# A change to a kernel

A Trainium2 kernel in raw Bass. Each change is traced through the code before it is run; then its result is given, and at the end why.

## The inputs

From the reference program:

~~~python
kernel_name = 'mk_gnn_resnorm_d2_gnn_r8_f34a00'
~~~

The reference program's inputs, by name, type and shape:

~~~text
x: float32 [3125, 1024]
src: int32 [50000]
dst: int32 [50000]
L0_gnn_W: float32 [1024, 1024]
L0_gnn_att_src: float32 [4, 256]
L0_gnn_att_dst: float32 [4, 256]
L0_gnn_bias: float32 [1024]
L1_gnn_rms_w: float32 [1024]
L1_gnn_W_down: float32 [1024, 256]
L1_gnn_Wl: float32 [256, 256]
L1_gnn_Wr: float32 [256, 256]
L1_gnn_att: float32 [4, 64]
L1_gnn_W_up: float32 [256, 1024]
~~~

## The kernel

This version passes the check below. Parts that the changes do not touch are left out, as marked.

~~~python
import concourse.bass as bass
from concourse import mybir
from contextlib import ExitStack
F32 = mybir.dt.float32
I32 = mybir.dt.int32
BF16 = mybir.dt.bfloat16
ALU = mybir.AluOpType
ACT = mybir.ActivationFunctionType
AX = mybir.AxisListType
P = 128
N, E, D, H, C = 3125, 50000, 1024, 4, 256
HID = 256
HD = HID // H
KD = D // P
KH = HID // P
NT = -(-N // P)
# ... lines 17 to 20 left out
NC = -(-E // P)
# ... lines 22 to 24 left out
U = 4
LOWT = BF16
WN = 64
NW = -(-N // WN)
NWP = 2 * NT
T = -(-(NC + NW - 1) // (2 * U)) * 2 * U
MISS = 4096.0
TB = T // NB
NG = T // U
NGC = -(-NC // U)
RINGC = 64
GU = 5
NU = NG // GU
LAG = 3
# ... lines 39 to 44 stand in the diff
BIG = 1e30
SLOPE = 0.2
# ... lines 47 to 52 left out
XLW = HID + H
XRW = HID + 2 * H
HS = HD + 2
def wait(eng, sem, value):
    if not isinstance(value, int) or value > 0:
        eng.wait_ge(sem, value)
class Chain:
    def __init__(self, eng, sem, per=0, base=0):
        self.eng, self.sem, self.per, self.base, self.k = eng, sem, per, base, 0
# ... lines 62 to 68 left out
def pipelined(eng, n, stages, ahead=4, ring=2, unroll=1, stops=()):
    last = n + max(lag for lag, _ in stages)
    first = ahead + -ahead % ring
    body = ring * unroll
    count = max(0, (n - first) // body)
    def turns(v0, v1):
        for v in range(v0, min(v1, last)):
            for lag, f in stages:
                t = v - lag
                if 0 <= t < n:
                    f(t, t % ring, t // ring)
    turns(0, first)
    at, end = first, first + count * body
    for stop, act in [*stops, (end, None)]:
        assert at <= stop <= end and (stop - first) % body == 0
        if stop > at:
            with eng.Fori(0, (stop - at) // body) as i:
                for par in range(body):
                    for lag, f in stages:
                        c = at + par - lag
                        f(body * i + c, c % ring, unroll * i + c // ring)
        at = stop
        if act:
            act()
    turns(end, last)
def bc(ap, shape):
    return ap.to_broadcast(shape)
class StepTiles:
    def __init__(self, eng, dtab, name, steps=U, tiles=NT):
        self.eng, self.dtab, self.steps, self.tiles = eng, dtab, steps, tiles
        self.regs = [eng.alloc_register(f"{name}_d{j}") for j in range(steps)]
    def load(self, g):
        self.eng.reg_load(self.regs, self.dtab[0:1, bass.ds(g * self.steps, self.steps)])
        return [self.eng.snap(r, min_val=0, max_val=self.tiles - 1) for r in self.regs]
class PoolGather:
    def __init__(self, pool, rows, bound):
        self.pool, self.bound, self.rows = pool, bound, rows
        pool.reg_mov(bound, rows - 1)
    def wait(self, sem, value):
        if isinstance(value, int) and value <= 0:
            return
        self.pool.wait_ge(sem, value)
        self.pool.reg_alu(self.bound, self.bound, self.rows - 1, ALU.min)
    def rows_of(self, out, table, idx):
        return self.pool.indirect_dma_start(out, None, table, bass.IndirectOffsetOnAxis(ap=idx, axis=0),
                                            bounds_check=self.bound, oob_is_err=False)
ROW = E // 125
EC = -(-E // P)
# ... lines 117 to 119 left out
def order_edges(nc, sem, psum, dst, src, dst_t, src_t, bound, load_weights, arena,
                constants):
    assert KEY_BLOCKS * KEYS == E and ROW * 125 == E
    with ExitStack() as ph:
        def sb(name, shape, dt=F32):
            return ph.enter_context(nc.sbuf_tensor("order_" + name, shape, dt))
# ... lines 126 to 136 left out
        edge = sb("edge", [P, EC])
# ... lines 138 to 245 left out
def gnn_kernel(nc, x, src, dst, w0, att_s, att_d, bias, rms_w, w_down, wl, wr, att1, w_up, out):
    dst_t = nc.dram_tensor("dst_ordered", (E,), I32, kind="Internal").ap()
    src_t = nc.dram_tensor("src_ordered", (E,), I32, kind="Internal").ap()
    edge_t = nc.dram_tensor("edge_table", (T, 4 * P), F32, kind="Internal").ap()
    local_t = nc.dram_tensor("local_dst", (T, P), BF16, kind="Internal").ap()
    low_t = nc.dram_tensor("src_low", (T, P), BF16, kind="Internal").ap()
# ... lines 252 to 258 stand in the diff
        return top.enter_context(nc.semaphore(name))
    setup_sems = []
# ... lines 261 to 266 stand in the diff
        ident = keep("ident", [P, P])
        iotar = keep("iotar", [P, P])
        pidx = keep("pidx", [P, 1])
        ldst = keep("ldst", [P, T])
        wdst = keep("wdst", [P, T])
        isrc = keep("isrc", [P, T], I32)
# ... lines 273 to 275 left out
        dtab, wtab, ctab, tick = tabs[0:1, :], tabs[32:33, :], tabs[64:65, :], tabs[96:97, :]
# ... lines 277 to 285 left out
        front = top.enter_context(ExitStack())
        w_sb = front.enter_context(nc.sbuf_tensor("w0_sb", [P, KD, D], F32))
        ga = front.enter_context(nc.sbuf_tensor("ga", [P, NGC * U, H], F32))
        nt0 = front.enter_context(nc.sbuf_tensor("nt0", [P, NT, PARTS, 2 * H], BF16))
        as0 = front.enter_context(nc.sbuf_tensor("as0", [P, NT, PARTS, H], BF16))
        chi = front.enter_context(nc.sbuf_tensor("chi", [P, NPICK, U], F32))
        xT_all = acc[:].rearrange("p t (k n) -> p t k n", k=KD)
        bound = nc.gpsimd.alloc_register("row_bound")
        psum = top.enter_context(nc.psum_tensor("banks", [P, 8, 512], F32))
# ... lines 295 to 300 stand in the diff
            gather = PoolGather(pool, N, bound)
            for p in turns:
                if p >= 2:
# ... lines 304 to 313 stand in the diff
                return ph.enter_context(nc.sbuf_tensor(name, shape, dt))
            w9f = w9[:].rearrange("p t n -> p (t n)")
            atts, attd = w9f[:, 0:D], w9f[:, D:2 * D]
            NJ = 4
            junk = w9f[:, 2 * D:2 * D + NJ * C].rearrange("p (j n) -> p j n", j=NJ)
            NPAIR = -(-NT // 2)
            GROUPS, COLS = 4, 32
            QUADS = [range(q, min(q + GROUPS, NPAIR)) for q in range(0, NPAIR, GROUPS)]
# ... lines 322 to 382 left out
            s_lt = setup_sem("s_ltst")
# ... lines 384 to 391 left out
            s_at = setup_sem("s_at")
            s_all = setup_sem("s_all")
            s_as = setup_sem("s_as")
            s_low = setup_sem("s_low")
            s_lowst = setup_sem("s_lowst")
            def load_weights(sp):
                sp.dma_start(atts, att_s.rearrange("h c -> (h c)").partition_broadcast(P)).then_inc(s_att, 16)
                sp.dma_start(attd, att_d.rearrange("h c -> (h c)").partition_broadcast(P)).then_inc(s_att, 16)
                for k in range(KD):
                    sp.dma_start(w_sb[:, k, :], w0[k * P:(k + 1) * P, :]).then_inc(s_w[k >= W_FIRST], 16)
# ... lines 402 to 723 left out
        rows = w_sb[:].rearrange("p (g j) n -> p g j n", g=2)
        with ExitStack() as ph:
            def sb(name, shape, dt=F32):
                return ph.enter_context(nc.sbuf_tensor(name, shape, dt))
            xp_st = sb("xp_st", [P, 2, D])
            bias_bc = sb("bias_bc", [P, D])
            lt = sb("lt_bc", [P, GU, U, P], BF16)
            onehot_t = sb("onehot_t", [P, 2, U, P], BF16)
# ... lines 732 to 739 left out
            KEPT = 12
# ... lines 741 to 765 stand in the diff
                with eng.Fori(1, PICK_UNITS // 2) as pair:
# ... lines 767 to 770 left out
            with nc.Block() as block:
# ... lines 772 to 775 left out
                def _(sp):
                    sp.dma_start(bias_bc[:], bias.partition_broadcast(P)).then_inc(s_bias, 16)
# ... lines 778 to 832 left out
                def _(pe):
                    tiles = StepTiles(pe, dtab, "p1")
# ... lines 835 to 928 left out
                def _(dve):
# ... lines 930 to 933 left out
                    def onehots(g, i, s, m):
                        dve.wait_ge(s_lt[i], 16 * m + 16)
                        wait(dve, s_pg, g - 1)
                        nc.vector.tensor_scalar(onehot_t[:, s].rearrange("p j e -> p (j e)"),
                                                lt[:, i].rearrange("p j e -> p (j e)"), pidx[:], None,
                                                ALU.is_equal).then_inc(s_ot, 1)
# ... lines 940 to 1089 left out
                    last.then_inc(s_xe, 1)
                    scan.end(link.k)
        with ExitStack() as ph:
            def sb(name, shape, dt=F32):
# ... lines 1094 to 1099 stand in the diff
            s_o = sem("p2_o")
            s_pa = sem("p2_pa")
            s_mm = sem("p2_mm")
            s_acc = sem("p2_acc")
            with nc.Block() as block:
                @block.gpsimd
                def _(pool):
                    nc.gpsimd.memset(acc[:, NU:NT, :], 0.0).then_inc(s_zero, 1)
                    gather = PoolGather(pool, N, bound)
                    for i in range(2):
                        gather.wait(s_xs[i], 16 * ((NT - 1) // 2))
                    gather.wait(s_last_xp, 32)
                    for i in range(T):
                        g, j = i // U, i % U
                        if i == 2 * U:
                            gather.wait(s_clr, 1)
                        gather.wait(s_mm, i - 3 * U + 1)
                        gather.rows_of(slots[g % 3][:, j, :], xp_t, isrc[:, i:i + 1]).then_inc(s_r[g % 3][j], 16)
                @block.scalar
                def _(act):
                    def weights(g, s, m):
                        s = s % 2
                        act.wait_ge(s_o, g + 1)
                        for j in range(U):
                            wait(act, s_mm, (g - 2) * U + j + 1)
                            for h in range(H):
                                last = nc.scalar.activation(wone[:, s, j, h, :], onehot[:, s, j, :], ACT.Copy,
                                                            scale=w9[:, bass.ds(g * U + j, 1), h:h + 1].rearrange("p a b -> p (a b)"))
# ... lines 1128 to 1149 left out
                def _(dve):
                    tiles = StepTiles(dve, wtab, "p2", U, NW)
# ... lines 1152 to 1184 left out
        with ExitStack() as ph:
            def sb(name, shape, dt=F32):
                return ph.enter_context(nc.sbuf_tensor(name, shape, dt))
            zn = sb("zn", [P, NT, W9])
            wd = sb("wd", [P, KD, HID])
            rmsw = sb("rmsw", [P, KD])
            wlr = sb("wlr", [P, KH, 2 * XLW])
            att_bc = sb("att_bc", [P, HID])
# ... lines 1193 to 1196 left out
            eps = sb("eps", [P, 2])
            xpt = sb("xpt", [P, 3, D])
            xin = sb("xin5", [P, 3, D])
            g0 = w9[:].rearrange("p t n -> p (t n)")[:, 0:3 * D].rearrange("p (s n) -> p s n", s=3)
            y = sb("y", [P, 3, D])
            xT = sb("xT5", [P, 2, KD, P])
            st = sb("st5", [P, 2, 12])
            mv = sb("mv", [P, 2, 2])
            mark = sb("mark5", [P, 1])
            sd = sb("sd", [P, 2])
            rs = sb("rs", [P, 2, 2])
            ss = sb("ss", [P, 2])
            sr = sb("sr", [P, 2])
            rr = sb("rr", [P, 2])
            hd = sb("hd", [P, 2, HID])
            hT = sb("hT", [P, 2, KH, P])
            xls = sb("xls", [P, 2, XLW])
            tmp2 = sb("tmp52", [P, HID])
            relu_part = sb("relu_part", [P, H])
# ... lines 1216 to 1235 stand in the diff
                    def store_x1(t, s, m):
                        s2, m2, s3, m3 = slots(s, m)
                        order.wait(S["x1"], t + 1)
                        pool.dma_start(x1_t[bass.ds(t * P, P), :], y[:, s3, :]).then_inc(s_x1s[s3], 16)
                    def store_xl(t, s, m):
                        s2, m2, s3, m3 = slots(s, m)
                        order.wait(S["sf"], t + 1)
                        pool.dma_start(xl_t[bass.ds(t * P, P), :], xls[:, s2, 0:XLW]).then_inc(s_xls[s2], 16)
                    pipelined(pool, NT, [(3, store_x1), (6, store_xl)], AHEAD, 6)
                @block.sync
                def _(sp):
                    def load_sums(t, s, m):
                        s2, m2, s3, m3 = slots(s, m)
                        wait(sp, S["mv"], t - 2)
# ... lines 1250 to 1252 left out
                                             accw[WN * a:WN * (a + 1), bass.ds(2 * t + b, 1), :]
                                             .rearrange("p a n -> p (a n)")).then_inc(s_g[s3], 16)
# ... lines 1255 to 1277 stand in the diff
                    for s in range(2):
# ... lines 1279 to 1287 stand in the diff
                            last = nc.scalar.activation(
                                g0[:, s3, h * C:(h + 1) * C], g0[:, s3, h * C:(h + 1) * C], ACT.Copy,
                                scale=rz[:, bass.ds(t, 1), h:h + 1].rearrange("p a n -> p (a n)"))
                        last.then_inc(S["y0"], 1)
                    def deviation(t, s, m):
                        s2, m2, s3, m3 = slots(s, m)
                        act.wait_ge(S["mv"], t + 1)
                        nc.scalar.activation(sd[:, s2:s2 + 1], mv[:, s2, 1:2], ACT.Sqrt, bias=eps[:, 0:1])                          .then_inc(S["sd"], 1)
                    def normalise(t, s, m):
                        s2, m2, s3, m3 = slots(s, m)
                        act.wait_ge(S["rs"], t + 1)
                        nc.scalar.activation(y[:, s3, :], y[:, s3, :], ACT.Identity, bias=rs[:, s2, 1:2],
                                             scale=rs[:, s2, 0:1]).then_inc(S["x1"], 1)
                        act.wait_ge(S["E"], t + 1)
# ... lines 1302 to 1307 stand in the diff
                                             psum[:, 2 * s2:2 * s2 + 2].rearrange("p a b -> p (a b)"),
                                             ACT.Copy).then_inc(S["xT"], 1)
                    def take_hT(t, s, m):
                        s2, m2, s3, m3 = slots(s, m)
                        act.wait_ge(S["ht"], t + 1)
                        wait(act, S["lr"], t - 1)
                        nc.scalar.activation(hT[:, s2].rearrange("p k n -> p (k n)"), psum[:, 5, 0:HID],
                                             ACT.Copy).then_inc(S["hT"], 1)
                    def take_xlr(t, s, m):
                        s2, m2, s3, m3 = slots(s, m)
                        act.wait_ge(S["lr"], t + 1)
                        wait(act, S["sf"], t - 1)
                        wait(act, s_xls[s2], 16 * m2)
                        nc.scalar.activation(xls[:, s2, :], psum[:, 6, 0:XLW], ACT.Copy).then_inc(S["xlr"], 1)
                        nc.scalar.activation(xr[:, bass.ds(t, 1), 0:XLW].rearrange("p a n -> p (a n)"),
                                             psum[:, 7, 0:XLW], ACT.Copy).then_inc(S["xlr"], 1)
                    pipelined(act, NT, [(5, take_hT), (6, take_xlr), (3, normalise), (3, take_xT), (2, deviation),
                                        (0, divide)], AHEAD, 6)
                @block.tensor
                def _(pe):
                    for b in range(2):
                        last = nc.tensor.matmul(psum[WN * b:WN * (b + 1), 0, 0:NT * W9], ident[:, 0:WN],
# ... lines 1330 to 1336 stand in the diff
                        wait(pe, S["xT"], t - 1)
                        for k in range(KD):
                            last = nc.tensor.transpose(psum[:, 2 * s2 + k // 4, (k % 4) * P:(k % 4 + 1) * P],
                                                       y[:, s3, k * P:(k + 1) * P], ident[:])
                        last.then_inc(S["tr"], 1)
# ... lines 1342 to 1347 stand in the diff
                                                    start=(k == 0), stop=(k == KD - 1))
                        last.then_inc(S["hp"], 1)
                    def transposes_h(t, s, m):
                        s2, m2, s3, m3 = slots(s, m)
                        pe.wait_ge(S["hd"], t + 1)
                        wait(pe, S["hT"], t)
                        for k in range(KH):
                            last = nc.tensor.transpose(psum[:, 5, k * P:(k + 1) * P], hd[:, s2, k * P:(k + 1) * P], ident[:])
                        last.then_inc(S["ht"], 1)
                    def left_right(t, s, m):
                        s2, m2, s3, m3 = slots(s, m)
                        pe.wait_ge(S["hT"], t + 1)
                        if isinstance(t, int) and t == 0:
                            pe.wait_ge(S["wd"], 2)
                        wait(pe, S["xlr"], 2 * t)
# ... lines 1363 to 1367 left out
                        last.then_inc(S["lr"], 1)
                    pipelined(pe, NT, [(5, transposes_h), (4, down), (3, transposes), (5, left_right)], AHEAD, 6)
                @block.vector
                def _(dve):
                    sums = Chain(dve, sem("n_zc"))
                    dve.wait_ge(S["zt"], 1)
                    sums(nc.vector.tensor_copy(zn[:].rearrange("p t n -> p (t n)"), psum[:, 0, 0:NT * W9]))
# ... lines 1375 to 1387 stand in the diff
                        for k in range(KH):
                            for i in range(2):
                                for h in range(H):
                                    n = (k * 2 + i) * H + h
                                    w_cols = i * XLW + h * HD
# ... lines 1393 to 1396 left out
                        last.then_inc(S["wd"], 1)
                    def combine(t, s, m):
# ... lines 1399 to 1418 left out
                    def factors(t, s, m):
# ... lines 1420 to 1423 left out
                        nc.vector.tensor_scalar(rs[:, s2, 1:2], mv[:, s2, 0:1], rs[:, s2, 0:1], -1.0, ALU.mult, ALU.mult)                            .then_inc(S["rs"], 1)
                        nc.vector.tensor_scalar(ss[:, s2:s2 + 1], mv[:, s2, 1:2], rs[:, s2, 0:1], rs[:, s2, 0:1],
                                                ALU.mult, ALU.mult).then_inc(S["E"], 1)
                    def rms(t, s, m):
# ... lines 1428 to 1430 left out
                    def scale_h(t, s, m):
# ... lines 1432 to 1435 left out
                        nc.vector.tensor_scalar(hd[:, s2, :], psum[:, 4, 0:HID], rr[:, s2:s2 + 1], None, ALU.mult)                            .then_inc(S["hd"], 1)
                    linkS = Chain(dve, sem("n_sfc"), 3)
                    def self_logit(t, s, m):
# ... lines 1439 to 1441 left out
                        dve.wait_ge(S["xlr"], 2 * t + 2)
                        wait(dve, S["sf"], t)
                        linkS(nc.vector.tensor_tensor(tmp2[:], xls[:, s2, 0:HID], xrt[:, 0:HID], ALU.add))
                        nc.vector.tensor_tensor(both[:], xls[:, s2, HID:XLW], xrt[:, HID:XLW], ALU.add)
                        linkS(nc.vector.scalar_tensor_tensor(out=tmp2[:], in0=tmp2[:], scalar=0.0, in1=att_relu[:],
                                                             op0=ALU.max, op1=ALU.mult))
# ... lines 1448 to 1454 stand in the diff
        scan_buf = scan_rows.enter_context(nc.sbuf_tensor("scan_buf", [P, 4 * SCAN], F32))
        v, sv, fw, bw = (scan_buf[0:TB, i * SCAN:(i + 1) * SCAN].rearrange("p (b h e) -> p b h e", b=NB, h=H) for i in range(4))
# ... lines 1457 to 1459 left out
        with ExitStack() as ph:
            def sb(name, shape, dt=F32):
                return ph.enter_context(nc.sbuf_tensor(name, shape, dt))
# ... lines 1463 to 1475 stand in the diff
            s_fetched, s_ot, s_pg, s_pr, s_sc, s_pd, s_pt, s_lg = (
                sem("q_" + n) for n in "fetched ot pg pr sc pd pt lg".split())
            PE_STOPS = [n + 3 + -(n + 3) % 4 for n in block_end]
            OLDEST = (NW - 1) // U
            with nc.Block() as block:
                @block.gpsimd
                def _(pool):
                    gather = PoolGather(pool, N, bound)
                    for g in range(NGC + 2):
                        if g >= 2:
                            gather.wait(s_r[g % 2], 64 * (g // 2))
                            gather.wait(s_fetched, g - 2)
                            nc.gpsimd.memset(tick[:, g - 2:g - 1], 0).then_inc(s_fetched, 1)
                        if g < NGC:
                            old = g - RINGC // U
                            if old >= 0:
                                gather.wait(s_xe[(old + OLDEST) % 4], 64 * ((old + OLDEST) // 4 + 1))
                                gather.wait(s_pg, old + OLDEST + 1)
                            for c in range(g * U, (g + 1) * U):
# ... lines 1495 to 1557 stand in the diff
                        for j in range(U):
                            nc.tensor.matmul(psum[:, 4 * s2 + j, 0:XRW], onehot_t[:, s2, j, :],
                                             xr[:, bass.ds(ds[j], 1), :].rearrange("p a n -> p (a n)"),
                                             start=True, stop=False)
                        pe.wait_ge(s_fetched, done)
# ... lines 1563 to 1566 left out
                        last.then_inc(s_pg, 1)
                    def transpose_logits(b):
                        pe.wait_ge(s_lg, block_end[b])
# ... lines 1570 to 1576 left out
                        pe.wait_ge(scan["sv"], scan.base["sv"] + b + 1)
                    pipelined(pe, NG, [(0, group)], 12, unroll=2,
# ... lines 1579 to 1593 stand in the diff
                        nc.vector.scalar_tensor_tensor(out=prod[:, s], in0=psum[:, 4 * s:4 * s + 4, 0:HID], scalar=0.0,
                                                       in1=bc(att_relu[:].unsqueeze(1), [P, U, HID]),
# ... lines 1596 to 1598 left out
                                                op=ALU.add, axis=AX.X).then_inc(s_pt, 1)
# ... lines 1600 to 1605 stand in the diff
                        nc.vector.tensor_tensor(v[:, b].rearrange("p (k h) e -> p k h e", k=2),
# ... lines 1607 to 1616 left out
                    def join(b):
# ... lines 1618 to 1629 stand in the diff
        wu = accf[:, SUMS0 + 2 * SUMS:][:, 0:KH * D].rearrange("p (k n) -> p k n", k=KH)
        xl_in = accf[:, 0:NWP * P].rearrange("p (w n) -> p w n", n=P)
        x1_in = accf[:, NT * D - 2 * D:].rearrange("p (s n) -> p s n", s=2)
        assert SUMS0 + 2 * SUMS + KH * D <= NT * D - 2 * D
        s_last = [sem("f_" + n) for n in ("wu", "xl")]
        s_x1 = [sem(f"f_x1{i}") for i in range(2)]
        with ExitStack() as ph:
            def sb(name, shape, dt=F32):
# ... lines 1638 to 1644 stand in the diff
                             xe_t.rearrange("(g a) p n -> g a p n", a=2)[bass.ds(g, 1)]
# ... lines 1646 to 1669 left out
            with nc.Block() as block:
                @block.sync
                def _(sp):
                    def load(g, s, m):
                        if isinstance(g, int) and g < FIRST:
                            return
                        wait(sp, s_ma, (g - 2) * U2)
                        wait(sp, s_mp, g - 2)
                        load_rows(sp, g, s)
# ... lines 1679 to 1693 left out
                def _(act):
                    def weights(g, s, m):
# ... lines 1696 to 1701 left out
                        for j in range(U2):
                            for h in range(POOL_HEADS, H):
                                last = nc.scalar.activation(
                                    msg[:, s, j, h, 0:HD], rows[:, r, j, h * HD:(h + 1) * HD], ACT.Copy,
                                    scale=w9[:, bass.ds(g * U2 + j, 1), h:h + 1].rearrange("p a b -> p (a b)"))
# ... lines 1707 to 1759 left out
        with ExitStack() as ph:
            def sb(name, shape, dt=F32):
                return ph.enter_context(nc.sbuf_tensor(name, shape, dt))
# ... lines 1763 to 1775 left out
            F = {n: sem("f_" + n) for n in "z eps zc own_w own_e own g tr gT up s mv sd D rs o".split()}
# ... lines 1777 to 1914 left out
def weigh_edges(nc, scan, tag, psum, w9, ident, isfirst, rs_f, rs_b, lead, pen, any_f, any_b, sums,
                first_rows, buffers, early, s_vd):
    with ExitStack() as ph:
        def sb(name, shape, dt=F32):
            return ph.enter_context(nc.sbuf_tensor(f"{tag}_{name}", shape, dt))
# ... lines 1920 to 2032 left out
def kernel(**inputs):
# ... lines 2034 to 2039 left out
    for name in _INS:
        a = np.ascontiguousarray(inputs[name])
        arrays["in_" + name] = a
        args.append(nc.dram_tensor("in_" + name, a.shape, mybir.dt.from_np(a.dtype), kind="ExternalInput").ap())
# ... lines 2044 to 2047 left out
~~~

## The check

Each version is built for the chip and then run in the instruction-level simulator with its race detector on. The run must end, and the outputs must be finite and agree with the reference within bounds. A version can fail by a data race, a semaphore race, a deadlock, NaN or inf, wrong values, a read of memory that it has not written, or a refusal by the build. The simulator fills memory that was never written with NaN and refuses most reads of bytes that still belong to an earlier tile. The race detector takes semaphore waits and drains, with what follows from them, as order. Queue order serves between TensorE's matmuls and transposes, except in the row-tile case below; on another engine it does not order a compute instruction's write after an earlier compute instruction's read, whatever the distance. It also counts as data races, when nothing orders them, two engines on one PSUM bank and 32-partition quadrant, reads included; two matmuls from different row tiles of one tiling mode into one bank and quadrant; and two Pool instructions in which different Q7 cores both read or both write the same 16 partitions, the cores being counted from each operand's start partition. A wait on an engine's compute instruction covers its earlier compute instructions. Most reads of SBUF or PSUM bytes last written under another tensor's name are refused, padding included.

## Change 1, to the kernel above

~~~diff
--- before.py
+++ after.py
@@ -39,6 +39,7 @@
 PICKS = (2, 4)
 PICK_UNITS = NGC // GU
 PICKED = [q for q in range(PICK_UNITS * GU) if q % GU in PICKS]
+APART = 256
 FETCHED = [q for q in range(NGC) if q not in PICKED]
 NPICK = len(PICKED)
 NO_DST = 8191
@@ -252,7 +253,7 @@
     as_t = nc.dram_tensor("a_src_table", (NP, H), F32, kind="Internal").ap()
     xp_t = nc.dram_tensor("xp_table", ((NT - 1) * P + WN, D), F32, kind="Internal").ap()
     x1_t = nc.dram_tensor("x1_table", (NP, D), F32, kind="Internal").ap()
-    xe_t = nc.dram_tensor("edge_rows", (NG, P, U * XLW), F32, kind="Internal").ap()
+    xe_t = nc.dram_tensor("edge_rows", (NG, P, U * HID), F32, kind="Internal").ap()
     xl_t = nc.dram_tensor("xl_table", (NP, XLW), F32, kind="Internal").ap()
     top = ExitStack()
     def sem(name):
@@ -261,6 +262,10 @@
     def setup_sem(name):
         setup_sems.append(nc.alloc_semaphore(name=name))
         return setup_sems[-1]
+    first_sems = []
+    def first_sem(name):
+        first_sems.append(nc.alloc_semaphore(name=name))
+        return first_sems[-1]
     with top:
         def keep(name, shape, dt=F32):
             return top.enter_context(nc.sbuf_tensor(name, shape, dt))
@@ -295,6 +300,8 @@
         s_xp = sem("p1_xp")
         s_ga = [sem(f"p1_ga{i}") for i in range(2)]
         s_fetched = sem("p1_fetched")
+        s_apart = sem("p1_apart")
+        apart = front.enter_context(nc.sbuf_tensor("apart", [P, APART], F32))
         EARLY = 1
         FIRST_K = 4
         def fetch_sources(pool, turns):
@@ -304,10 +311,15 @@
                     gather.wait(s_ga[p % 2], 64 * (p // 2))
                     q = FETCHED[p - 2]
                     gather.wait(s_fetched, q)
+                    gather.wait(s_apart, min(p, len(FETCHED)) * U)
                     nc.gpsimd.memset(tick[:, q:q + 1], 0).then_inc(s_fetched, 2 if q + 1 in PICKED else 1)
                 if p < len(FETCHED):
                     for c in range(FETCHED[p] * U, (FETCHED[p] + 1) * U):
                         gather.rows_of(ga[:, c, :], as_t, csrc[:, c:c + 1]).then_inc(s_ga[p % 2], 16)
+                        spaced = p * U + c % U
+                        gather.wait(s_apart, spaced)
+                        gather.wait(s_fetched, FETCHED[p - 1] if c % U == 0 and p >= 2 else 0)
+                        nc.gpsimd.memset(apart[:], 0.0).then_inc(s_apart, 1)
             return gather
         with ExitStack() as ph:
             def sb(name, shape, dt=F32):
@@ -741,25 +753,25 @@
             v, sv, fw, bw = (acc[0:TB, KEPT + 2 * i:KEPT + 2 * i + 2, :].rearrange("p t (b h e) -> p (t b) h e", b=2, h=H)
                              for i in range(4))
             assert NB == 4 and KEPT + 8 < NU and GU * NU == NG
-            s_bias = sem("p1_bias")
+            nc.clear_and_free_semaphores(setup_sems)
+            s_bias = first_sem("p1_bias")
             s_xe = sem("p1_xe")
             s_xs = [sem(f"p1_xs{i}") for i in range(2)]
-            s_lt = [sem(f"p1_lt{i}") for i in range(GU)]
-            s_low = [sem(f"p1_low{i}") for i in range(2)]
-            s_ot = sem("p1_ot")
-            s_pg = sem("p1_pg")
-            s_at = sem("p1_at")
-            s_es = sem("p1_es")
-            s_lg = sem("p1_lg")
-            s_hl = sem("p1_onehot_low")
-            s_hp = sem("p1_looked_up")
-            s_hm = sem("p1_chosen")
-            s_hd = sem("p1_picked")
+            s_lt = [first_sem(f"p1_lt{i}") for i in range(GU)]
+            s_low = [first_sem(f"p1_low{i}") for i in range(2)]
+            s_ot = first_sem("p1_ot")
+            s_pg = first_sem("p1_pg")
+            s_at = first_sem("p1_at")
+            s_es = first_sem("p1_es")
+            s_lg = first_sem("p1_lg")
+            s_hl = first_sem("p1_onehot_low")
+            s_hp = first_sem("p1_looked_up")
+            s_hm = first_sem("p1_chosen")
+            s_hd = first_sem("p1_picked")
             s_vd = sem("scan_v")
             s_ts = sem("scan_self")
             s_wv = sem("scan_wv")
             s_ws = sem("scan_ws")
-            nc.clear_and_free_semaphores(setup_sems)
             def pairs(eng, unit):
                 for u in range(2):
                     unit(u, u, u)
@@ -1094,6 +1106,7 @@
                 return ph.enter_context(nc.sbuf_tensor(name, shape, dt))
             rows_c = sb("rows0_c", [P, 1, U, D])
             slots = [rows[:, 0], rows[:, 1], rows_c[:, 0]]
+            nc.clear_and_free_semaphores(first_sems)
             onehot = sb("onehot0", [P, 2, U, WN])
             wone = sb("wone", [P, 2, U, H, WN])
             accw = acc[:].rearrange("p t (w n) -> p (t w) n", w=2)
@@ -1216,20 +1229,19 @@
             both = sb("both", [P, H])
             att_lin = w9[:].rearrange("p t n -> p (t n)")[:, 3 * D:3 * D + HID]
             att_relu = sb("att_relu", [P, HID])
-            names = "ldw clr zt z wd y0 B mv sd D rs x1 E sr rr tr xT hp hd ht hT lr xlr sf att".split()
+            names = "ldw ldd clr zt z wd y0 B mv sd D rs x1 E sr rr tr xT hp hd ht hT lr xlr sf att".split()
             S = {n: sem("n_" + n) for n in names}
             s_ld = [sem(f"n_ld{i}") for i in range(3)]
             s_g = [sem(f"n_g{i}") for i in range(3)]
             s_x1s = [sem(f"n_x1s{i}") for i in range(3)]
             s_xls = [sem(f"n_xls{i}") for i in range(2)]
-            N_LDW = 3 + KH * 2
+            N_LDW = 1 + KH * 2
             AHEAD = 12
             def slots(s, m):
                 return s % 2, 3 * m + s // 2, s % 3, 2 * m + s // 3
             with nc.Block() as block:
                 @block.gpsimd
                 def _(pool):
-                    nc.gpsimd.memset(xin[:], 0.0).then_inc(S["clr"], 1)
                     nc.gpsimd.memset(eps[:, 0:1], LN_EPS).then_inc(S["clr"], 1)
                     nc.gpsimd.memset(eps[:, 1:2], RMS_EPS).then_inc(S["clr"], 1)
                     order = PoolGather(pool, N, bound)
@@ -1255,23 +1267,17 @@
                     def load(t, s, m):
                         s2, m2, s3, m3 = slots(s, m)
                         wait(sp, S["mv"], t - 2)
-                        if isinstance(t, int) and t == 0:
-                            sp.wait_ge(S["clr"], 1)
                         rows, xp_rows = (N_LAST, WN) if isinstance(t, int) and t == NT - 1 else (P, P)
                         sp.dma_start(xpt[0:xp_rows, s3, :], xp_t[bass.ds(t * P, xp_rows), :]).then_inc(s_ld[s3], 16)
                         for r0, r1 in LAST_PARTS if rows == N_LAST else ((0, P),):
                             sp.dma_start(xin[r0:r1, s3, :], x[bass.ds(t * P + r0, r1 - r0), :]).then_inc(s_ld[s3], 16)
-                    def load_weights(t, s, m):
-                        if not isinstance(t, int) or t:
+                    def load_down(t, s, m):
+                        if not isinstance(t, int) or t != 1:
                             return
                         with nc.allow_non_contiguous_dma(reason="rms weights by rows of W_down, once"):
-                            sp.dma_start(rmsw[:], rms_w.rearrange("(k p) -> p k", p=P)).then_inc(S["ldw"], 16)
-                        sp.dma_start(wd[:], w_down.rearrange("(k p) n -> p k n", p=P)).then_inc(S["ldw"], 16)
-                        sp.dma_start(att_bc[:], att1.rearrange("h c -> (h c)").partition_broadcast(P)).then_inc(S["ldw"], 16)
-                        for k in range(KH):
-                            sp.dma_start(wlr[:, k, 0:HID], wl[k * P:(k + 1) * P, :]).then_inc(S["ldw"], 16)
-                            sp.dma_start(wlr[:, k, XLW:XLW + HID], wr[k * P:(k + 1) * P, :]).then_inc(S["ldw"], 16)
-                    pipelined(sp, NT, [(0, load_sums), (0, load), (0, load_weights)],
+                            sp.dma_start(rmsw[:], rms_w.rearrange("(k p) -> p k", p=P)).then_inc(S["ldd"], 16)
+                        sp.dma_start(wd[:], w_down.rearrange("(k p) n -> p k n", p=P)).then_inc(S["ldd"], 16)
+                    pipelined(sp, NT, [(0, load_sums), (0, load), (0, load_down)],
                               AHEAD, 6)
                     for s in range(3):
                         sp.wait_ge(s_x1s[s], 16 * ((NT + 2 - s) // 3))
@@ -1279,9 +1285,18 @@
                         sp.wait_ge(s_xls[s], 16 * ((NT + 1 - s) // 2))
                 @block.scalar
                 def _(act):
+                    act.dma_start(att_bc[:], att1.rearrange("h c -> (h c)").partition_broadcast(P)).then_inc(S["ldw"], 16)
+                    for k in range(KH):
+                        act.dma_start(wlr[:, k, 0:HID], wl[k * P:(k + 1) * P, :]).then_inc(S["ldw"], 16)
+                        act.dma_start(wlr[:, k, XLW:XLW + HID], wr[k * P:(k + 1) * P, :]).then_inc(S["ldw"], 16)
+                    act.wait_ge(S["clr"], 2)
+                    nc.scalar.activation(sd[:, 0:1], eps[:, 0:1], ACT.Sqrt)
                     act.wait_ge(S["z"], 1)
-                    act.wait_ge(S["clr"], 3)
                     def divide(t, s, m):
+                        if isinstance(t, int) and t == 2:
+                            return
+                        scale_sums(t, s, m)
+                    def scale_sums(t, s, m):
                         s2, m2, s3, m3 = slots(s, m)
                         act.wait_ge(s_g[s3], 64 * m3 + 64)
                         for h in range(H):
@@ -1302,6 +1317,8 @@
                         nc.scalar.activation(sr[:, s2:s2 + 1], ss[:, s2:s2 + 1], ACT.Sqrt, bias=eps[:, 1:2])                          .then_inc(S["sr"], 1)
                     def take_xT(t, s, m):
                         s2, m2, s3, m3 = slots(s, m)
+                        if isinstance(t, int) and t == 0:
+                            scale_sums(2, 2, 0)
                         act.wait_ge(S["tr"], t + 1)
                         wait(act, S["hp"], t - 1)
                         nc.scalar.activation(xT[:, s2].rearrange("p k n -> p (k n)"),
@@ -1330,7 +1347,6 @@
                                                 zacc[:, b::2, :], start=True, stop=True)
                     last.then_inc(S["zt"], 1)
                     pe.wait_ge(S["z"], 1)
-                    pe.wait_ge(S["wd"], 1)
                     def transposes(t, s, m):
                         s2, m2, s3, m3 = slots(s, m)
                         pe.wait_ge(S["x1"], t + 1)
@@ -1342,6 +1358,8 @@
                     def down(t, s, m):
                         s2, m2, s3, m3 = slots(s, m)
                         pe.wait_ge(S["xT"], t + 1)
+                        if isinstance(t, int) and t == 0:
+                            pe.wait_ge(S["wd"], 1)
                         wait(pe, S["hd"], t)
                         for k in range(KD):
                             last = nc.tensor.matmul(psum[:, 4, 0:HID], xT[:, s2, k, :], wd[:, k, :],
@@ -1375,13 +1393,17 @@
                     divisor(nc, sums, zn[:], noself, wself, rz, sw, 0.0).then_inc(S["z"], 1)
                     linkB = Chain(dve, S["B"], 3)
                     linkD = Chain(dve, S["D"], 1)
+                    def prepare_down(t, s, m):
+                        if not isinstance(t, int) or t != 0:
+                            return
+                        dve.wait_ge(S["ldd"], 32)
+                        for k in range(KD):
+                            last = nc.vector.tensor_scalar(wd[:, k, :], wd[:, k, :], rmsw[:, k:k + 1], None, ALU.mult)
+                        last.then_inc(S["wd"], 1)
                     def prepare(t, s, m):
                         if not isinstance(t, int) or t != 1:
                             return
                         dve.wait_ge(S["ldw"], 16 * N_LDW)
-                        for k in range(KD):
-                            last = nc.vector.tensor_scalar(wd[:, k, :], wd[:, k, :], rmsw[:, k:k + 1], None, ALU.mult)
-                        last.then_inc(S["wd"], 1)
                         nc.vector.tensor_scalar(att_lin, att_bc[:], SLOPE, None, ALU.mult)
                         nc.vector.tensor_scalar(att_relu[:], att_bc[:], 1.0 - SLOPE, None, ALU.mult).then_inc(S["att"], 1)
                         dve.wait_ge(S["att"], 1)
@@ -1448,7 +1470,7 @@
                         linkS(nc.vector.tensor_reduce(out=relu_part[:], in_=tmp2[:].rearrange("p (h c) -> p h c", h=H),
                                                       op=ALU.add, axis=AX.X))
                         nc.vector.tensor_tensor(xrt[:, XLW:XRW], relu_part[:], both[:], ALU.add).then_inc(S["sf"], 1)
-                    pipelined(dve, NT, [(3, factors), (2, combine), (2, prepare), (4, scale_h), (6, self_logit), (3, rms)],
+                    pipelined(dve, NT, [(3, factors), (3, prepare_down), (2, combine), (2, prepare), (4, scale_h), (6, self_logit), (3, rms)],
                               AHEAD, 6)
         SCAN = NB * H * P
         scan_rows = top.enter_context(ExitStack())
@@ -1463,13 +1485,19 @@
             LTR = 4
             att_bc = sb("att_bc6", [P, HID])
             lt = sb("lt6", [P, LTR, U, P], BF16)
+            gtab = sb("gtab6", [1, NG, 3 * U], I32)
             onehot_t = sb("onehot_t6", [P, 2, U, P])
+            away = sb("away6", [P, U * P])
+            edge = sb("edge6", [P, 2])
             assert NT * D - RINGC * XLW >= NT * XRW
             rows = accf[:, NT * D - RINGC * XLW:NT * D].rearrange("p (c n) -> p c n", n=XLW)
             prod = sb("prod6", [P, 2, U, HID])
             part = sb("part6", [P, 2, U, H])
             att_relu = sb("att_relu6", [P, HID])
             s_att = sem("q_att")
+            s_ab = sem("q_ab")
+            s_edge = sem("q_edge")
+            s_tab = sem("q_tab")
             s_lt = [sem(f"q_lt{i}") for i in range(LTR)]
             s_r = [sem(f"q_r{i}") for i in range(2)]
             s_xe = [sem(f"q_xe{i}") for i in range(4)]
@@ -1495,63 +1523,56 @@
                                 gather.rows_of(rows[:, c % RINGC, :], xl_t, csrc[:, c:c + 1]).then_inc(s_r[g % 2], 16)
                 @block.sync
                 def _(sp):
-                    chunks = StepTiles(sp, ctab, "q1_s", U, NGC * U)
-                    slot = [sp.alloc_register(f"q1_sslot{j}") for j in range(U)]
-                    last_group = sp.alloc_register("q1_slast")
-                    group_of = sp.alloc_register("q1_slast_bounded")
-                    def store_rows(g, s, m):
-                        cs = chunks.load(g)
-                        for j in range(U):
-                            sp.reg_alu(slot[j], chunks.regs[j], RINGC - 1, ALU.bitwise_and)
-                        ss = [sp.snap(r, min_val=0, max_val=RINGC - 1) for r in slot]
-                        sp.reg_alu(last_group, chunks.regs[U - 1], 2, ALU.logical_shift_right)
-                        sp.reg_alu(group_of, last_group, 0, ALU.max)
-                        sp.wait_ge(s_fetched, sp.snap(group_of, min_val=0, max_val=NGC - 1) + 1)
-                        wait(sp, s_xe[s], 64 * m)
-                        for j in range(U):
-                            sp.dma_start(xe_t[bass.ds(g, 1), :, j * XLW:(j + 1) * XLW].rearrange("a p n -> p (a n)"),
-                                         rows[:, bass.ds(ss[j], 1), :].rearrange("p a n -> p (a n)")).then_inc(s_xe[s], 16)
-                    pipelined(sp, NG, [(0, store_rows)], 4, 4)
+                    def load(g, s, m):
+                        wait(sp, s_ot, g - (LTR - 1))
+                        sp.dma_start(lt[:, s].rearrange("p j e -> p (j e)"),
+                                     local_t[bass.ds(g * U, U), :].rearrange("j e -> (j e)").partition_broadcast(P))\
+                          .then_inc(s_lt[s], 16)
+                    pipelined(sp, NG, [(0, load)], 4, 4)
                     for i in range(4):
                         sp.wait_ge(s_xe[i], 64 * (-(-(NG - i) // 4)))
                 @block.scalar
                 def _(act):
                     act.dma_start(att_bc[:], att1.rearrange("h c -> (h c)").partition_broadcast(P)).then_inc(s_att, 16)
-                    def load(g, s, m):
-                        wait(act, s_ot, g - (LTR - 1))
-                        act.dma_start(lt[:, s].rearrange("p j e -> p (j e)"),
-                                      local_t[bass.ds(g * U, U), :].rearrange("j e -> (j e)").partition_broadcast(P))\
-                           .then_inc(s_lt[s], 16)
-                    def next_load(g, s, m):
-                        if not isinstance(g, int) or g >= LTR:
-                            load(g, s, m)
+                    entry = [act.alloc_register(f"q1_s{j}") for j in range(U)]
+                    act.wait_ge(s_tab, 1)
+                    def store_rows(g, s, m):
+                        act.reg_load(entry, gtab[0:1, bass.ds(g, 1), U:2 * U].rearrange("p a n -> p (a n)"))
+                        ss = [act.snap(r, min_val=0, max_val=RINGC - 1) for r in entry]
+                        wait(act, s_xe[s], 64 * m)
+                        for j in range(U):
+                            act.dma_start(xe_t[bass.ds(g, 1), :, j * HID:(j + 1) * HID].rearrange("a p n -> p (a n)"),
+                                          rows[:, bass.ds(ss[j], 1), 0:HID].rearrange("p a n -> p (a n)")).then_inc(s_xe[s], 16)
                     def self_logits(g, s, m):
                         s2 = s % 2
                         act.wait_ge(s_pg, g + 1)
                         nc.scalar.activation(w9[:, bass.ds(g * U, U), 0:2 * H], psum[:, 4 * s2:4 * s2 + 4, HID:XRW],
                                              ACT.Copy).then_inc(s_sc, 1)
-                    for g in range(LTR):
-                        load(g, g, 0)
+                    def onehots(g, s, m):
+                        act.wait_ge(s_lt[s], 16 * m + 16)
+                        wait(act, s_ot, g)
+                        nc.scalar.activation(away[:], lt[:, s].rearrange("p j e -> p (j e)"), ACT.Abs,
+                                             bias=edge[:, 0:1]).then_inc(s_ab, 1)
+                        act.wait_ge(s_ab, g + 1)
+                        wait(act, s_pg, g - 1)
+                        nc.scalar.activation(onehot_t[:, s % 2].rearrange("p j e -> p (j e)"), away[:], ACT.Relu,
+                                             bias=edge[:, 1:2], scale=-1.0).then_inc(s_ot, 1)
+                    act.wait_ge(s_edge, 2)
                     def take_self(b):
                         act.wait_ge(scan["t1"], scan.base["t1"] + b + 1)
                         nc.scalar.activation(sv[:, b].rearrange("p (k h) e -> p k (h e)", k=2), psum[0:TB, 2:4, 0:2 * P], ACT.Copy).then_inc(scan["sv"], 1)
-                    pipelined(act, NG, [(0, next_load), (LTR, self_logits)], 2 * LTR, LTR,
+                    pipelined(act, NG, [(LTR, self_logits), (LTR, store_rows), (2, onehots)], 2 * LTR, LTR,
                               stops=[(n + LTR, lambda b=b: take_self(b)) for b, n in enumerate(PE_STOPS)])
                 @block.tensor
                 def _(pe):
-                    tiles = StepTiles(pe, dtab, "q1")
-                    chunks = StepTiles(pe, ctab, "q1_c", U, NGC * U)
-                    slot = [pe.alloc_register(f"q1_slot{j}") for j in range(U)]
-                    last_group = pe.alloc_register("q1_last")
+                    entry = [pe.alloc_register(f"q1_{j}") for j in range(2 * U + 1)]
+                    pe.wait_ge(s_tab, 1)
                     group_of = pe.alloc_register("q1_last_bounded")
                     def group(g, s2, m):
-                        ds = tiles.load(g)
-                        cs = chunks.load(g)
-                        for j in range(U):
-                            pe.reg_alu(slot[j], chunks.regs[j], RINGC - 1, ALU.bitwise_and)
-                        ss = [pe.snap(r, min_val=0, max_val=RINGC - 1) for r in slot]
-                        pe.reg_alu(last_group, chunks.regs[U - 1], 2, ALU.logical_shift_right)
-                        pe.reg_alu(group_of, last_group, 0, ALU.max)
+                        pe.reg_load(entry, gtab[0:1, bass.ds(g, 1), 0:2 * U + 1].rearrange("p a n -> p (a n)"))
+                        ds = [pe.snap(r, min_val=0, max_val=NT - 1) for r in entry[:U]]
+                        ss = [pe.snap(r, min_val=0, max_val=RINGC - 1) for r in entry[U:2 * U]]
+                        pe.reg_alu(group_of, entry[2 * U], 0, ALU.max)
                         done = pe.snap(group_of, min_val=0, max_val=NGC - 1) + 1
                         pe.wait_ge(s_ot, g + 1)
                         wait(pe, s_pd, g - 1)
@@ -1579,15 +1600,6 @@
                               stops=[(n, lambda b=b: transpose_logits(b)) for b, n in enumerate(PE_STOPS)])
                 @block.vector
                 def _(dve):
-                    def onehots(g, s, m):
-                        dve.wait_ge(s_lt[s], 16 * m + 16)
-                        wait(dve, s_pg, g - 1)
-                        nc.vector.tensor_scalar(onehot_t[:, s % 2].rearrange("p j e -> p (j e)"),
-                                                lt[:, s].rearrange("p j e -> p (j e)"), pidx[:], None,
-                                                ALU.is_equal).then_inc(s_ot, 1)
-                    def next_onehots(g, s, m):
-                        if not isinstance(g, int) or g >= 2:
-                            onehots(g, s, m)
                     def reduce(g, s, m):
                         s = s % 2
                         dve.wait_ge(s_sc, g + 1)
@@ -1600,6 +1612,12 @@
                         dve.wait_ge(s_pt, g + 1)
                         logits = w9[:, bass.ds(g * U, U), 0:H]
                         nc.vector.tensor_tensor(logits, logits, part[:, s], ALU.add).then_inc(s_lg, 1)
+                    nc.vector.tensor_copy(gtab[:, :, 0:U], dtab.rearrange("p (g j) -> p g j", j=U))
+                    nc.vector.tensor_scalar(gtab[:, :, U:2 * U], ctab.rearrange("p (g j) -> p g j", j=U), RINGC - 1, None,
+                                            ALU.bitwise_and)
+                    nc.vector.tensor_scalar(gtab[:, :, 2 * U:2 * U + 1],
+                                            ctab.rearrange("p (g j) -> p g j", j=U)[:, :, U - 1:U], 2, None,
+                                            ALU.logical_shift_right).then_inc(s_tab, 1)
                     link = Chain(dve, sem("l1_scan_chain"))
                     def take_logits(b):
                         dve.wait_ge(scan["t1"], scan.base["t1"] + b + 1)
@@ -1618,12 +1636,12 @@
                         link(nc.vector.tensor_tensor(fw[:, b], fw[:, b], bw[:, b], ALU.max))
                         dve.wait_ge(scan["sv"], scan.base["sv"] + b + 1)
                         link(nc.vector.tensor_tensor(fw[:, b], fw[:, b], sv[:, b], ALU.max))
-                    for g in range(2):
-                        onehots(g, g, 0)
+                    nc.vector.tensor_scalar(edge[:, 0:1], pidx[:], -1.0, None, ALU.mult).then_inc(s_edge, 1)
+                    nc.vector.memset(edge[:, 1:2], 1.0).then_inc(s_edge, 1)
                     dve.wait_ge(s_att, 16)
                     nc.vector.tensor_scalar(att_relu[:], att_bc[:], 1.0 - SLOPE, None, ALU.mult).then_inc(s_pr, 1)
                     dve.wait_ge(s_pr, 1)
-                    pipelined(dve, NG, [(0, next_onehots), (1, reduce)], 4, LTR,
+                    pipelined(dve, NG, [(1, reduce)], 4, LTR,
                               stops=[stop for b, n in enumerate(PE_STOPS) for stop in (
                                   (n, lambda b=b: take_logits(b)), (n + 4, lambda b=b: scan_heads(b, 0)),
                                   (n + 8, lambda b=b: scan_heads(b, 2)), (n + 12, lambda b=b: join(b)))])
@@ -1638,7 +1656,7 @@
                 return ph.enter_context(nc.sbuf_tensor(name, shape, dt))
             U2 = 2 * U
             NG2 = T // U2
-            rows = sb("rows8", [P, 3, U2, XLW])
+            rows = sb("rows8", [P, 3, U2, HID])
             s_r = [sem(f"r_r{i}") for i in range(3)]
             def load_rows(sp, g, s):
                 sp.dma_start(rows[:, s].rearrange("p (a j) n -> p a (j n)", a=2),
~~~

### Trace

1. Hunks in order.
- `APART` is added. `xe_t` narrows to `U * HID`. `first_sem` is a new list of semaphores.
- `s_apart` and the `apart` tile (1 KiB per partition) are new. `fetch_sources` gains memsets and waits.
- `setup_sems` is now cleared before thirteen p1 names are allocated, and most of those names go into `first_sems`.
- `first_sems` is cleared before the p2 block.
- Normalise phase: `ldd` is added, `N_LDW` becomes 1 + 2·KH, the `xin` memset goes, `wd`/`rmsw` load at t=1, `att_bc`/`wlr` load on the scalar queue, a Sqrt writes `sd[:, 0:1]`, and `divide(2)` moves into `take_xT(0)`. PE's `wd` wait moves to `down(0)`, and `prepare_down` is added.
- Edge phase: `gtab6`, `away6`, `edge6`, `s_ab`, `s_edge` and `s_tab` are added. Row stores move SP to ACT, `lt` loads ACT to SP, and one-hots DVE to ACT.
- `rows8` narrows to HID.

2. Sizes. NT=25, NC=391, NW=49, T=ceil(439/8)·8=440, NG=110, NGC=98, KH=2, KD=8, N_LAST=53. `gtab6` takes 110·12·4=5280 bytes, `away6` 2048 and `edge6` 8. The total for that phase cannot be formed from the printed lines.

3. `fetch_sources`: can a wait ask for too much? Before memset number p·4+(c%4) exactly that many have been issued, so `gather.wait(s_apart, spaced)` is reachable, and it orders successive writes of `apart`. At retirement `min(p, len(FETCHED)) * U` is the number issued. The `s_fetched` wait: at p=2 the tick for q=0 gives 1=FETCHED[1]. At p=3, q=1 adds 2, giving 3=FETCHED[2]. At p=4, q=3 adds 2, giving 5=FETCHED[3]. The pattern repeats every five groups. For p<2 the value is 0 and returns.

4. The early clear: can a recycled semaphore be incremented before it is cleared? `nc.clear_and_free_semaphores(setup_sems)` stands in front of `s_bias = first_sem("p1_bias")`, so `s_bias` may take a freed number, and SP increments it by DMA at the start of the block. If it does, safety needs the clear to be ordered before that increment. The printed code has no explicit barrier, and the Trainium skill does not say what the call emits. The old position had the same exposure for any semaphore allocated inside the block. This stays as residual risk.

5. `first_sems` is cleared after the p1 block. Does p2 use one? Printed p2 lines name `s_xs`, `s_last_xp`, `s_clr`, `s_zero`, `s_r`, `s_mm` and `s_o`; `s_xe` and `s_xs` stay outside the list. Lines 1128 to 1149 and 1152 to 1184 are left out.

6. Normalise, loads. `ldw` receives one `att_bc` and four `wlr` DMAs: 80=16·5, equal to the wait. `ldd` receives two: 32. Only full totals are waited for, as the skill's DMA page requires of a shared count. `clr` gets two memsets, and ACT waits for 2.

7. Without the `xin` memset, does tile 24 read NaN? It uses s3=0. Slot 0 received all 128 rows at tiles 0, 3, ..., 21, so rows 53 to 127 hold tile 21's finite rows, under the same name. The old code left the same bytes there by then.

8. The preheating Sqrt writes `sd[:, 0:1]`, which `deviation(0)` writes again. Is the pair ordered? `deviation(0)` waits `mv` ≥ 1. That comes from combine(0), which needs `y0` from ACT's divide(0), issued after the Sqrt. The wait covers it.

9. Moved divide. ACT at v=2: deviation(0), with divide(2) skipped. At v=3: normalise(0), take_xT(0) with `scale_sums(2, 2, 0)`, deviation(1), divide(3). `y0` still rises for tiles 0,1,2,3. s=2, m=0 gives s3=2, m3=0, so the wait is `s_g[2]` ≥ 64, and its load has no unmet wait. DVE's combine(1) at v=3 needs `y0` 2, present; combine(2) at v=4 needs 3. take_xT(0) needs `tr` from transposes(0), which needs x1 only. No cycle.

10. `wd`: prepare_down(0) and prepare(1) both run at DVE v=3, in that order, giving 1 then 2. PE's down(0) at v=4 waits for 1 and left_right for 2. SP issues load_down at v=1 without dependence. Removing PE's early wait leaves bank 0 protected by `pe.wait_ge(S["z"], 1)`, since `z` follows the DVE copy.

11. `gtab`: DVE writes three column ranges, the last incrementing `s_tab`; PE and ACT wait for it before `reg_load`. Ranges 0:4, 4:8 and 8:9 match PE's nine registers and ACT's `U:2 * U`. Input partition 64 with output partition 0 involves one SBUF input, so the two-input quadrant hazard does not arise. In raw-bit mode AND and shift are exact. The `max` with 0 is kept in `group_of`. The width of `tabs` is left out.

12. One-hots on ACT. `edge` is -pidx and 1. Abs gives |l−p|, Relu of 1−|l−p| gives 1 only on equality of integers, and large sentinels give 0. `away` is rewritten after `wait(act, s_ot, g)`, which covers Relu(g−1). Relu(g) waits `s_ab` ≥ g+1. The `onehot_t` slot waits `s_pg` ≥ g−1, which covers group g−2. `lt` slot reuse: load(g) waits `s_ot` ≥ g−3, that is Relu(g−4). `s_edge` ≥ 2 stands in front of the loop.

13. Row stores: the `s_fetched` wait is gone. Who orders the gather before the DMA read? At each v ACT runs self_logits(g) first, which waits `s_pg` ≥ g+1. PE's group g waited `s_fetched` ≥ done, and Pool ticks after `s_r`. The chain reaches the DMA. For reuse, Pool waits `s_xe` and `s_pg` for step old+12. For g=16: step 12, `s_xe[0]` ≥ 256, which is four stores' groups (0, 4, 8, 12).

14. Deadlock through the ring? Pool's gather g needs store(g−4), issued at ACT v=g. Before it come onehots up to g−3 and self_logits(g−4), which needs PE group g−4 and chunk groups up to g−4, ticked at Pool turn g−2. PE group g needs `pd` ≥ g−1 through self_logits(g−2) and onehots(g), both at ACT v=g+2, needing from PE only `pg` ≥ g−1. No cycle.

15. Stops: ACT reaches n+4 with self_logits(n−1) and onehots(n+1) done, needing `pg` n, and PE has n groups before `transpose_logits`. Then `t1` releases take_self, and `sv` releases PE. The longest lag stays 4, so the loop bounds and assertions hold. Last trip: v=113 stores group 109, and SP waits for 64 times the group count per slot, 28,28,27,27.

16. Widths: store columns `j * HID`, rows `0:HID`, `xe_t` U·HID and `rows8` U2·HID agree. Printed readers of `rows` stop at H·HD=256. Pool's reader is left out.

17. Weighing: no printed line fails. Riskiest are the recycled semaphores of step 4, unclosed by printed code, and ACT's store without `s_fetched`, closed by `act.wait_ge(s_pg, g + 1)`. Space in the edge phase is a smaller doubt. The forecast is a pass, with a semaphore race the likeliest alternative.

Verdict before the run: it passes the check (chance of passing: 70 in 100).

### Result

The version failed with a semaphore race.

~~~text
SemaphoreRace: SP (I-3131) increments semaphore 105:p1_bias from 0 to 16 but is not ordered after Pool (I-1646), which cleared it: on hardware the increment may land before that and be discarded.
~~~

## Trying a fix

Step 4 found this fault and left it as residual risk: `p1_bias` took number 105, freed by the `setup_sems` clear put in front of it, and SP's increment from 0 to 16 (I-3131) is not ordered after Pool's clearing instruction (I-1646). The `first_sems` clear in front of `p2_o` repeats the slip.

~~~diff
--- before.py
+++ after.py
@@ -754,5 +754,4 @@
                              for i in range(4))
             assert NB == 4 and KEPT + 8 < NU and GU * NU == NG
-            nc.clear_and_free_semaphores(setup_sems)
             s_bias = first_sem("p1_bias")
             s_xe = sem("p1_xe")
@@ -773,4 +772,5 @@
             s_wv = sem("scan_wv")
             s_ws = sem("scan_ws")
+            nc.clear_and_free_semaphores(setup_sems)
             def pairs(eng, unit):
                 for u in range(2):
@@ -1107,5 +1107,4 @@
             rows_c = sb("rows0_c", [P, 1, U, D])
             slots = [rows[:, 0], rows[:, 1], rows_c[:, 0]]
-            nc.clear_and_free_semaphores(first_sems)
             onehot = sb("onehot0", [P, 2, U, WN])
             wone = sb("wone", [P, 2, U, H, WN])
@@ -1115,4 +1114,5 @@
             s_mm = sem("p2_mm")
             s_acc = sem("p2_acc")
+            nc.clear_and_free_semaphores(first_sems)
             with nc.Block() as block:
                 @block.gpsimd
~~~

Each clear now follows the printed allocations of its block, so those semaphores cannot take the numbers it frees; later phases can, with a block likely ordering them after Pool. Both lists are still recycled. Beside the passing kernel one more semaphore, `s_apart`, is live at the first clear, probably within the limit. Semaphores allocated in left-out p2 lines and edge-phase space remain doubtful. A pass is more likely than not. Chance of passing: 77 in 100.

The patched version passed the check.

The run confirms that, with both clears after the printed allocations, no race is reported and the other checks hold; it was not run on a chip. The patch cures the fault: `p1_bias` can no longer take a number that the clear frees. The `first_sems` hunks were not tested alone, so a race there is unproven. Given up is reuse of freed setup numbers by the p1 names, and of freed p1 numbers by the four p2 names.

## Why change 1 failed

The rule comes from the message: an increment of a recycled semaphore must be ordered after the clear. The code supplies the unguarded one, since the `bias_bc` load with `.then_inc(s_bias, 16)` waits on nothing. Before the change, `s_bias` was allocated while the setup semaphores were still held, which kept their numbers from it.

A chip is exposed too: the Trainium skill's overview page says that engines are ordered only through semaphores. A lost increment would leave any wait for the bias load short, likely a hang; not run.

The trace in hindsight. Step 4 reached the exact lines and the exact increment, then set the matter aside with "The old position had the same exposure for any semaphore allocated inside the block." That does not cover the names at issue: `s_bias` to `s_ws` are allocated in front of the block, and in the old order none of them could take a freed setup number. The moved line itself showed this.

Step 5 asked only whether p2 still uses a name in `first_sems`. It did not ask whether `s_o`, `s_pa`, `s_mm` and `s_acc`, allocated after that clear, reuse its numbers. Step 17 ranked the risk first among alternatives yet forecast a pass, and its "no printed line fails" is false: the printed `bias_bc` load carries the increment that the message names.

Step 1 miscounts: eighteen p1 names, not thirteen, are allocated after the moved clear, twelve of them through `first_sem`.

To carry over. When a clear-and-free of semaphores moves ahead of allocations, treat each later name as a possible holder of a number just cleared. For each one, look for an order from the clear to its first increment, DMA increments with no wait before them first.
